# A change to a kernel

A Trainium2 kernel in raw Bass. Each change is traced through the code before it is run; then its result is given, and at the end why.

## The inputs

From the reference program:

~~~python
kernel_name = 'mk_decoder_preln_d1_seqx_r4_a67b9c'
~~~

The reference program's inputs, by name, type and shape:

~~~text
x: float32 [16, 256, 256]
ctx_1024: float32 [16, 256, 256]
L0_attn_wq: float32 [256, 256]
L0_attn_bq: float32 [256]
L0_attn_wk: float32 [256, 256]
L0_attn_bk: float32 [256]
L0_attn_wv: float32 [256, 256]
L0_attn_bv: float32 [256]
L0_attn_wo: float32 [256, 256]
L0_attn_bo: float32 [256]
L0_attn_freq_filter: float32 [16, 16]
L0_attn_phase_shift: float32 [16, 16]
L0_attn_ln_gamma: float32 [256]
L0_attn_ln_beta: float32 [256]
L0_xattn_Wi: float32 [256, 256]
L0_xattn_bi: float32 [256]
L0_xattn_Wg: float32 [256, 256]
L0_xattn_bg: float32 [256]
L0_xattn_A: float32 [256, 256]
L0_xattn_Bm: float32 [256, 256]
L0_xattn_Wo: float32 [256, 256]
L0_xattn_bo: float32 [256]
L0_xattn_decay: float32 [1, 16, 1]
L0_ffn_gate_w: float32 [8, 256]
L0_ffn_we_gate: float32 [8, 256, 256]
L0_ffn_we_up: float32 [8, 256, 256]
L0_ffn_we_down: float32 [8, 256, 256]
L0_ffn_ws_gate: float32 [512, 256]
L0_ffn_ws_up: float32 [512, 256]
L0_ffn_ws_down: float32 [256, 512]
~~~

## The kernel

This version passes the check below. Parts that the changes do not touch are left out, as marked.

~~~python
from contextlib import ExitStack
import numpy as np
import concourse.bass as bass
from concourse import mybir
P = 128
B, S, E = 16, 256, 256
KB = E // P
SB = S // P
NF = S // 2
HEADS = 16
EPS = 1e-5
F32 = mybir.dt.float32
# ... lines 13 to 37 left out
    last = 1.0 - 2.0 * (f % 2)
# ... lines 39 to 60 left out
CH = 16
UP = 2.0 ** 14
# ... lines 63 to 65 left out
def build(nc, a, out):
    ctx = ExitStack()
    with ctx:
        def sb(name, shape, dt=F32, stack=ctx):
            return stack.enter_context(nc.sbuf_tensor(name, shape, dt))
        def sem(name, stack=ctx):
            return stack.enter_context(nc.semaphore(name))
        bank = [ctx.enter_context(nc.psum_tensor(f"bank{i}", [P, 512], F32)) for i in range(8)]
        resid = sb("resid", [P, B, SB, E])
        tok2 = sb("tok2", [P, B * SB * E])
        tok3 = sb("tok3", [P, B * SB * E])
        ln_x = tok2[:, :].rearrange("p (b k e) -> p b k e", b=B, k=SB)
        gate_all = tok2[:, :].rearrange("p (k b s) -> p k b s", k=KB, b=B)
        inp_all = tok3[:, :].rearrange("p (k b s) -> p k b s", k=KB, b=B)
        mhalf = sb("mhalf", [P, 2])
        w = {name: sb(name, [P, KB, E]) for name in ("wi_t", "wg_t", "a_t", "bm_t", "wxo_t")}
        w["ws_gate_t"] = sb("ws_gate_t", [P, KB, NSH * P])
        w["ws_up_t"] = sb("ws_up_t", [P, KB, NSH * P])
        w["ws_down_t"] = sb("ws_down_t", [P, NSH, E])
        w["gate_t"] = sb("gate_t", [P, KB, NEXP])
        cols = {name: sb("col_" + name, [P, KB]) for name in ("bi", "bg", "decay")}
# ... lines 87 to 101 stand in the diff
        @block.sync
        def _(sp):
            sp.dma_start(out.rearrange("b (k p) e -> p b k e", p=P), resid[:, :, :, :]).then_inc(done, 16)
            sp.wait_ge(done, 16)
def dump_states(nc, out, states, sem):
    done = sem("dumped")
    with nc.Block() as block:
        @block.sync
        def _(sp):
            for k in range(KB):
# ... lines 112 to 118 stand in the diff
            return sb_(name, shape, dt, ctx)
        def sem(name):
            return sem_(name, ctx)
# ... lines 122 to 124 left out
        fwd = sb("fwd", [P, SB, 2 * NF])
        inv = sb("inv", [P, 2, S])
        minus0 = sb("minus0", [P, NF])
        evens = sb("evens", [P, 2 * NF])
        rows = sb("rows", [1, 2 * NF])
        cols = sb("cols", [P, 2])
# ... lines 131 to 146 stand in the diff
        mv1 = sb("mv1", [P, SB, 2])
        ve1 = sb("ve1", [P, SB])
        rstd1 = sb("rstd1", [P, SB])
        xn = sb("xn", [P, SB, E])
        fxt = sb("fxt", [P, KB, 2 * NF])
# ... lines 152 to 156 left out
        pn = sb("pn", [1, E])
        em = sb("em", [P, E])
        en = sb("en", [1, E])
# ... lines 160 to 165 stand in the diff
        st2 = sb("st2", [P, SB, 6])
        mv2 = sb("mv2", [P, SB, 2])
        ve2 = sb("ve2", [P, SB])
        rstd2 = sb("rstd2", [P, SB])
        waited = sem("waited")
        loaded = sem("weights_loaded")
        rows_loaded = sem("rows_loaded")
# ... lines 173 to 175 left out
        scaled = sem("filter_applied")
        ln1_stats, ln1_aggr, ln1_ve, ln1_rstd = sem("ln1_stats"), sem("ln1_aggr"), sem("ln1_ve"), sem("ln1_rstd")
        xn_ready, xn_saved = sem("xn_ready"), sem("xn_saved")
# ... lines 179 to 184 stand in the diff
        def kxm(w):
            return w.rearrange("(k p) n -> p k n", p=P)
        def bcast(v, n):
            return v.rearrange("(o n) -> o n", o=1).broadcast_to([n, v.shape[0]])
        later = sem("later_loaded")
        zeros_ready, zero_stored = sem("zeros_ready"), sem("zero_stored")
        zeros = sb("zeros", [P, 8 * E])
        NLOAD = 10
        def program(body, eng):
            body(0, front=True, back=False, ahead=True)
            with eng.Fori(1, B - 1) as i:
                body(i, front=True, back=True, ahead=True)
            body(B - 1, front=True, back=True, ahead=False)
            body(B, front=False, back=True, ahead=False)
        with nc.Block() as block:
            @block.sync
            def _(sp):
                sp.dma_start(resid[:, 0], a["x"][0].rearrange("(k p) e -> p k e", p=P)).then_inc(x_loaded, 16)
# ... lines 203 to 209 left out
                sp.dma_start(evens[:, :], a["evens"]).then_inc(loaded, 16)
                sp.dma_start(rows[:, :], a["rows"]).then_inc(loaded, 16)
                sp.dma_start(cols[:, :], a["cols"]).then_inc(loaded, 16)
                with sp.Fori(1, B) as i:
                    sp.wait_ge(x_loaded, i * 16)
                    sp.dma_start(resid[:, i], a["x"].rearrange("b (k p) e -> p b k e", p=P)[:, i]).then_inc(x_loaded, 16)
                for k in range(KB):
                    sp.dma_start(ctx_all[:, k], a["ctx_t"].rearrange("b p k s -> k p b s")[k]).then_inc(later, 16)
                for name, tile in later_w.items():
                    sp.dma_start(tile[:, :, :], kxm(a[name])).then_inc(later, 16)
# ... lines 220 to 232 stand in the diff
                nc.gpsimd.memset(mhalf[:, :], -0.5).then_inc(fixed, 1)
                nc.gpsimd.memset(ones3[:, :], 1.0).then_inc(fixed, 1)
                nc.gpsimd.memset(one[:, :], 1.0).then_inc(fixed, 1)
                pool.wait_ge(fixed, 3)
                def deviation1(i):
                    pool.wait_ge(ln1_aggr, (i + 1) * 2)
                    pool.sem_inc(waited, 1)
                    nc.gpsimd.tensor_scalar(ve1[:, :], mv1[:, :, 1], EPS, None, ALU.add).then_inc(ln1_ve, 1)
                    pool.wait_ge(ln1_ve, i + 1)
                    nc.gpsimd.tensor_tensor(rstd1[:, :], ve1[:, :], mhalf[:, :], ALU.pow).then_inc(ln1_rstd, 1)
                def body(i, front, back, ahead):
                    if front:
                        pool.wait_ge(xn_ready, (i + 1) * 2)
                        nc.gpsimd.tensor_copy(ln_x[:, i], xn[:, :, :]).then_inc(xn_saved, 1)
                    if ahead:
                        deviation1(i + 1)
                    if back:
                        j = i - 1
                        nc.gpsimd.tensor_tensor(resid[:, j], resid[:, j], beta[:, :].rearrange("p (o e) -> p o e", o=1).broadcast_to([P, SB, E]), ALU.add).then_inc(bx_ready, 1)
                        pool.wait_ge(ln2_aggr, (j + 1) * 2)
                        pool.sem_inc(waited, 1)
                        nc.gpsimd.tensor_scalar(ve2[:, :], mv2[:, :, 1], EPS, None, ALU.add).then_inc(ln2_ve, 1)
# ... lines 255 to 261 stand in the diff
            def _(act):
                act.dma_start(gamma[:, :], bcast(a["ln_gamma"], P)).then_inc(rows_loaded, 16)
# ... lines 264 to 270 stand in the diff
                def body(i, front, back, ahead):
                    j = i - 1
                    if front:
# ... lines 274 to 276 left out
                        nc.scalar.activation(fxt[:, :, :].rearrange("p k f -> p (k f)"), bank[0][:, :], ACT.Copy).then_inc(fx_copied, 1)
                    if back:
                        act.wait_ge(a_done, j + 1)
                        nc.scalar.activation(em[:, :], bank[4][:, 0:E], ACT.Exp).then_inc(e_ready, 1)
                        nc.scalar.activation(en[:, :], bank[4][0:1, E:2 * E], ACT.Exp).then_inc(e_ready, 1)
# ... lines 282 to 292 left out
                    if back:
                        act.wait_ge(ot_done, j + 1)
                        act.wait_ge(rz_ready, j + 1)
                        for n in range(KB):
                            nc.scalar.activation(ot[:, n, :], bank[6][:, n * S:(n + 1) * S], ACT.Copy, scale=rz[:, n:n + 1]).then_inc(ot_ready, 1)
                    if front:
# ... lines 299 to 301 left out
                        nc.scalar.activation(vs[:, :, :].rearrange("p k f -> p (k f)"), bank[3][:, :], ACT.Copy).then_inc(v_copied, 1)
                program(body, act)
            @block.vector
            def _(dve):
# ... lines 306 to 312 stand in the diff
                nc.vector.tensor_copy(bias_hi[:, :], bias3[:, :]).then_inc(prep, 1)
                dve.wait_ge(prep, 3)
                nc.vector.tensor_tensor(bias_r[:, :], bias3[:, :], bias_hi[:, :], ALU.subtract).then_inc(prep, 1)
                dve.wait_ge(prep, 4)
                nc.vector.tensor_copy(bias_mid[:, :], bias_r[:, :]).then_inc(prep, 1)
                dve.wait_ge(prep, 5)
                nc.vector.tensor_tensor(bias3[:, :], bias_r[:, :], bias_mid[:, :], ALU.subtract).then_inc(prep, 1)
                dve.wait_ge(prep, 6)
                nc.vector.tensor_copy(bias_lo[:, :], bias3[:, :]).then_inc(prep, 1)
                dve.wait_ge(prep, 7)
                nc.vector.tensor_scalar(bias_r[:, :], bias_hi[:, :], eye3[:, 0:1], None, ALU.mult).then_inc(prep, 1)
                dve.wait_ge(prep, 8)
                nc.vector.scalar_tensor_tensor(bias_p[:, :], bias_mid[:, :], eye3[:, 1:2], bias_r[:, :], ALU.mult, ALU.add).then_inc(prep, 1)
                dve.wait_ge(prep, 9)
                nc.vector.scalar_tensor_tensor(bias_parts[:, :], bias_lo[:, :], eye3[:, 2:3], bias_p[:, :], ALU.mult, ALU.add).then_inc(prep, 1)
                for k in range(KB):
                    nc.vector.tensor_tensor(wqk[:, k, :], wqk[:, k, :], filt[:, :], ALU.mult).then_inc(scaled, 1)
                def layernorm1(i, first):
                    dve.wait_ge(x_loaded, (i + 1) * 16)
                    for k in range(SB):
                        nc.vector.bn_stats(st1[:, k, :], resid[:, i, k, :]).then_inc(ln1_stats, 1)
# ... lines 334 to 336 left out
                    dve.sem_inc(waited, 1)
                    for k in range(SB):
                        nc.vector.bn_aggr(mv1[:, k, :], st1[:, k, :]).then_inc(ln1_aggr, 1)
# ... lines 340 to 343 left out
                    for k in range(SB):
                        nc.vector.tensor_scalar(xn[:, k, :], resid[:, i, k, :], mv1[:, k, 0:1], rstd1[:, k:k + 1], ALU.subtract, ALU.mult).then_inc(xn_ready, 1)
                def body(i, front, back, ahead):
                    j = i - 1
                    if front:
                        dve.wait_ge(sq_done, i * 2 + 2)
                        nc.vector.scalar_tensor_tensor(mag[:, :], sqs[:, :], cols[:, 1:2], sqc[:, :], ALU.mult, ALU.add).then_inc(mag_done, 1)
                        if back:
                            dve.wait_ge(p_ready, 2 * i)
                        nc.vector.tensor_tensor(p2[0:1, E:2 * E], sqs[0:1, 0:E], sqs[0:1, E:2 * E], ALU.mult).then_inc(p2_done, 1)
                        dve.wait_ge(mag_done, i + 1)
                        nc.vector.tensor_tensor(p2[:, 0:E], mag[:, 0:E], mag[:, E:2 * E], ALU.mult).then_inc(p2_done, 1)
                    if back:
# ... lines 357 to 366 stand in the diff
                        dve.wait_ge(h_ready, j + 2)
                        for k in range(SB):
                            nc.vector.bn_stats(st2[:, k, :], hh[:, k, :]).then_inc(ln2_stats, 1)
                        dve.wait_ge(ln2_stats, j * 2 + 2)
                        dve.sem_inc(waited, 1)
                        for k in range(SB):
                            nc.vector.bn_aggr(mv2[:, k, :], st2[:, k, :]).then_inc(ln2_aggr, 1)
                        dve.wait_ge(ln2_aggr, j * 2 + 2)
                        for k in range(SB):
                            nc.vector.scalar_tensor_tensor(tt[:, k, :], hh[:, k, :], mv2[:, k, 0:1], gamma[:, :], ALU.subtract, ALU.mult).then_inc(t_ready, 1)
                        dve.wait_ge(t_ready, j * 2 + 2)
                        dve.wait_ge(ln2_rstd, j + 1)
                        dve.wait_ge(bx_ready, j + 1)
                        for k in range(SB):
                            nc.vector.scalar_tensor_tensor(resid[:, j, k, :], tt[:, k, :], rstd2[:, k:k + 1], resid[:, j, k, :], ALU.mult, ALU.add).then_inc(x2_ready, 1)
                        dve.wait_ge(x2_ready, j * 2 + 2)
                layernorm1(0, True)
                program(body, dve)
# ... lines 385 to 391 stand in the diff
                    j = i - 1
                    if front:
# ... lines 394 to 396 left out
                        for m in range(KB):
                            for k in range(SB):
                                last = nc.tensor.matmul(bank[0][:, m * S:(m + 1) * S], xn[:, k, m * P:(m + 1) * P], fwd[:, k, :], start=(k == 0), stop=(k == SB - 1))
                        last.then_inc(dft_done, 1)
                    if back:
                        pe.wait_ge(p_ready, j * 2 + 2)
                        nc.tensor.matmul(bank[4][:, 0:E], minus0[:, :], pm[:, :], start=True, stop=False)
                        nc.tensor.matmul(bank[4][:, 0:E], rows[:, 0:NF], pn[:, :], start=False, stop=True)
                        nc.tensor.matmul(bank[4][0:1, E:2 * E], cols[:, 0:1], pm[:, :], start=True, stop=True).then_inc(a_done, 1)
                    if front:
# ... lines 407 to 409 left out
                        for f in range(2):
                            for k in range(KB):
                                last = nc.tensor.matmul(bank[1 + f][:, :], fxt[:, k, f * P:(f + 1) * P], wqk[:, k, :], start=(k == 0), stop=(k == KB - 1 and f == 1))
                            if f == 0:
                                nc.tensor.matmul(bank[1][:, :], dc3[:, :], bias_parts[:, 0:2 * E], start=False, stop=True)
                        last.then_inc(qk_done, 1)
                    if back:
# ... lines 417 to 426 stand in the diff
                            last = nc.tensor.matmul(bank[3][:, f * E:(f + 1) * E], fxt[:, k, f * P:(f + 1) * P], wv[:, k, :], start=(k == 0), stop=(k == KB - 1 and f == 1))
                        if f == 0:
                            last = nc.tensor.matmul(bank[3][:, 0:E], dc3[:, :], bias_parts[:, 2 * E:3 * E], start=False, stop=True)
# ... lines 430 to 434 left out
                    if back:
                        pe.wait_ge(g_ready, j + 1)
                        for n in range(KB):
# ... lines 438 to 443 stand in the diff
                        pe.wait_ge(ot_ready, j * 2 + 2)
                        pe.wait_ge(h_ready, j + 1)
                        for s in range(SB):
                            for k in range(KB):
                                nc.tensor.matmul(bank[7][:, s * E:(s + 1) * E], ot[:, k, s * P:(s + 1) * P], wo[:, k, :], start=(k == 0), stop=False)
                            last = nc.tensor.matmul(bank[7][:, s * E:(s + 1) * E], ones3[:, :], bias_parts[:, 3 * E:4 * E], start=False, stop=True)
                        last.then_inc(y_done, 1)
                program(body, pe)
def recurrence_inputs(nc, sb_, sem_, bank, resid, gate_all, inp_all, mhalf, w, cols, ident):
    ctx = ExitStack()
    with ctx:
        def sb(name, shape, dt=F32):
            return sb_(name, shape, dt, ctx)
        def sem(name):
            return sem_(name, ctx)
        st = sb("st", [P, SB, 6])
        mv = sb("mv", [P, SB, 2])
        ve = sb("ve", [P, SB])
        rstd = sb("rstd", [P, SB])
        xq = sb("xq", [P, SB, E])
        decay = sb("decay_row", [P, KB, S])
        ones = sb("ones_row", [P, S])
        hbg = sb("hbg", [P, KB])
        sq = sb("sq", [P, KB, S])
        sums = sb("sums", [P, KB, S])
        ret = sb("ret", [P, KB, S])
        th = sb("th", [P, KB, S])
        waited = sem("waited2")
        fixed, halved = sem("ones_ready"), sem("rows_ready")
        ln_stats, ln_aggr, ln_ve, ln_rstd = sem("q_stats"), sem("q_aggr"), sem("q_ve"), sem("q_rstd")
        xq_ready, xt_done, sq_ready, sums_ready, ret_ready = sem("xq_ready"), sem("xt_done"), sem("sq_ready"), sem("sums_ready"), sem("ret_ready")
        inp_done, inp_ready, z_done, th_ready, gate_ready = sem("inp_done"), sem("inp_ready"), sem("z_done"), sem("th_ready"), sem("gate_ready")
        def program(body, eng):
# ... lines 477 to 484 left out
            body(B + 2, (3,))
        with nc.Block() as block:
            @block.gpsimd
            def _(pool):
                nc.gpsimd.memset(ones[:, :], 1.0).then_inc(fixed, 1)
                def body(i, stages):
                    if 0 in stages:
                        if 1 in stages:
                            pool.wait_ge(sums_ready, i * 2)
                        nc.gpsimd.tensor_tensor(sq[:, :, :], inp_all[:, :, i, :], inp_all[:, :, i, :], ALU.mult).then_inc(sq_ready, 1)
                        pool.wait_ge(ln_aggr, i * 2 + 2)
                        pool.sem_inc(waited, 1)
                        nc.gpsimd.tensor_scalar(ve[:, :], mv[:, :, 1], EPS, None, ALU.add).then_inc(ln_ve, 1)
                        pool.wait_ge(ln_ve, i + 1)
                        nc.gpsimd.tensor_tensor(rstd[:, :], ve[:, :], mhalf[:, :], ALU.pow).then_inc(ln_rstd, 1)
                program(body, pool)
            @block.vector
            def _(dve):
                dve.wait_ge(fixed, 1)
                for k in range(KB):
                    nc.vector.tensor_scalar(decay[:, k, :], ones[:, :], cols["decay"][:, k:k + 1], None, ALU.mult).then_inc(halved, 1)
                nc.vector.tensor_scalar(hbg[:, :], cols["bg"][:, :], 0.5, None, ALU.mult).then_inc(halved, 1)
                dve.wait_ge(halved, 3)
                def body(i, stages):
# ... lines 509 to 514 stand in the diff
                        if 2 in stages:
# ... lines 516 to 525 stand in the diff
                        for k in range(KB):
                            nc.vector.tensor_tensor_scan(sums[:, k, :], decay[:, k, :], sq[:, k, :], 0.0, ALU.mult, ALU.add).then_inc(sums_ready, 1)
                        dve.wait_ge(ln_rstd, i + 1)
                        for k in range(SB):
                            nc.vector.tensor_scalar(xq[:, k, :], resid[:, i, k, :], mv[:, k, 0:1], rstd[:, k:k + 1], ALU.subtract, ALU.mult).then_inc(xq_ready, 1)
                    if 3 in stages:
                        dve.wait_ge(th_ready, i * 2 - 4)
                        nc.vector.tensor_scalar(gate_all[:, :, i - 3, :], th[:, :, :], 0.5 * UP, 0.5 * UP, ALU.mult, ALU.add).then_inc(gate_ready, 1)
                program(body, dve)
            @block.scalar
            def _(act):
                act.wait_ge(halved, 3)
                def body(i, stages):
                    if 2 in stages:
                        act.wait_ge(inp_done, i - 1)
                        act.sem_inc(waited, 1)
                        for n in range(KB):
                            nc.scalar.activation(inp_all[:, n, i - 2, :], bank[1][:, n * S:(n + 1) * S], ACT.Identity, bias=cols["bi"][:, n:n + 1]).then_inc(inp_ready, 1)
                    if 3 in stages:
                        act.wait_ge(z_done, i - 2)
                        if not isinstance(i, int) or i > 3:
                            act.wait_ge(gate_ready, i - 3)
                        for n in range(KB):
                            nc.scalar.activation(th[:, n, :], bank[2][:, n * S:(n + 1) * S], ACT.Tanh, bias=hbg[:, n:n + 1], scale=0.5).then_inc(th_ready, 1)
                program(body, act)
# ... lines 551 to 564 stand in the diff
                            pe.wait_ge(inp_ready, i * 2 - 4)
                        for n in range(KB):
# ... lines 567 to 572 stand in the diff
                            pe.wait_ge(th_ready, i * 2 - 6)
                        for n in range(KB):
                            for k in range(KB):
                                last = nc.tensor.matmul(bank[2][:, n * S:(n + 1) * S], w["wg_t"][:, k, n * P:(n + 1) * P], inp_all[:, k, i - 3, :], start=(k == 0), stop=(k == KB - 1))
                        last.then_inc(z_done, 1)
                program(body, pe)
def recurrence(nc, sb_, sem_, bank, gate_all, state_all, w):
    ctx = ExitStack()
    NCH = S // CH
    W = KB * B
    with ctx:
        def sb(name, shape, dt=F32):
            return sb_(name, shape, dt, ctx)
        def sem(name):
            return sem_(name, ctx)
# ... lines 588 to 593 stand in the diff
        rest = [sb(f"rest_chunk{q}", [P, CH, KB, B]) for q in range(2)]
        state = [sb(f"state_chunk{q}", [P, CH, KB, B]) for q in range(2)]
        blend = sb("blend", [P, KB, B])
        blend_hi = sb("blend_hi", [P, KB, B], F16)
        blend_lo = sb("blend_lo", [P, KB, B], F16)
        split = sem("a_split")
        hi_ready, lo_ready = sem("blend_hi_ready"), sem("blend_lo_ready")
        acc = [bank[3 + q][:, :].rearrange("p (t n b) -> p t n b", t=CH, n=KB) for q in range(2)]
        waited = sem("waited3")
        staged, step_staged, prodded = sem("chunk_staged"), sem("chunk_copied"), sem("prod_ready")
        blended, stepped, tanh_done, saved = sem("blended"), sem("stepped"), sem("tanh_done"), sem("states_saved")
# ... lines 605 to 610 left out
            chunk(NCH - 2, 0, True, False)
            chunk(NCH - 1, 1, False, False)
        with nc.Block() as block:
            @block.gpsimd
# ... lines 615 to 642 stand in the diff
                def pieces(q):
                    for t in range(0, CH, CH // 2):
                        for n in range(KB):
                            for lhs, rhs in ((w["bm_t"], inp[q]), (a_down, rest[q])):
                                for k in range(KB):
                                    first = t == 0 and n == 0 and k == 0 and lhs is not a_down
                                    yield nc.tensor.matmul(acc[q][:, t:t + CH // 2, n, :], lhs[:, k, n * P:(n + 1) * P], rhs[:, t:t + CH // 2, k, :],
                                                           start=first, stop=False, skip_group_check=True)
                pe.wait_ge(split, 6)
                pe.wait_ge(staged, 1)
                for _ in pieces(0):
                    pass
                def chunk(c, q, more, two):
                    ahead = pieces(1 - q) if more else iter(())
                    for t in range(CH):
                        for part, (ready, operand, count) in enumerate(((hi_ready, blend_hi, 3), (lo_ready, blend_lo, 2))):
                            pe.wait_ge(ready, c * CH + (t + 1))
# ... lines 660 to 664 left out
                        last.then_inc(stepped, 1)
                        if more:
                            if t == 0:
                                pe.wait_ge(staged, c + 2)
# ... lines 669 to 671 left out
            def _(dve):
                nc.vector.tensor_scalar(a_down[:, :, :], w["a_t"][:, :, :], 1.0 / UP, None, ALU.mult).then_inc(split, 1)
# ... lines 674 to 681 left out
                def flat(ap):
                    return ap.rearrange("p k b -> p (k b)")
                def chunk(c, q, more, two):
# ... lines 685 to 691 stand in the diff
                        dve.wait_ge(blended, c * CH + (t + 1))
                        nc.vector.tensor_tensor(flat(blend_lo[:, :, :]), flat(blend[:, :, :]), flat(blend_hi[:, :, :]), ALU.subtract).then_inc(lo_ready, 1)
                program(chunk, dve)
            @block.scalar
            def _(act):
                act.wait_ge(zeroed, 1)
                act.sem_inc(tanh_done, 1)
                def chunk(c, q, more, two):
                    for t in range(CH):
                        if t == 0:
                            act.wait_ge(saved, c + 1)
# ... lines 703 to 719 stand in the diff
            return sb_(name, shape, dt, ctx)
# ... lines 721 to 726 stand in the diff
        rstd = sb("rstd3", [P, SB])
# ... lines 728 to 734 stand in the diff
            body(0, (0,))
            body(1, (0, 1))
            body(2, (0, 1, 2))
            body(3, (0, 1, 2, 3))
            with eng.Fori(4, B) as i:
                body(i, (0, 1, 2, 3))
            body(B, (1, 2, 3))
            body(B + 1, (2, 3))
            body(B + 2, (3,))
        def flat(ap):
            return ap.rearrange("p k s -> p (k s)")
        with nc.Block() as block:
# ... lines 747 to 762 stand in the diff
                def body(i, stages):
                    if 0 in stages:
# ... lines 765 to 770 stand in the diff
                            act.wait_ge(lg_done, i - 2)
                        nc.scalar.activation(flat(xt[:, :, :]), bank[1][:, :], ACT.Copy).then_inc(xt_ready, 1)
                        nc.scalar.activation(state_all[:, :, i - 2, :], bank[1][:, :].rearrange("p (k s) -> p k s", k=KB), ACT.Copy).then_inc(xt_ready, 1)
                program(body, act)
            @block.vector
            def _(dve):
# ... lines 777 to 783 stand in the diff
                        for k in range(SB):
                            nc.vector.bn_stats(st[:, k, :], resid[:, i - 1, k, :]).then_inc(ln_stats, 1)
                        dve.wait_ge(ln_stats, i * 2)
                        dve.sem_inc(waited, 1)
                        for k in range(SB):
                            nc.vector.bn_aggr(mv[:, k, :], st[:, k, :]).then_inc(ln_aggr, 1)
                    if 3 in stages:
                        dve.wait_ge(lg_done, i - 2)
                        nc.vector.tensor_copy(logits[:, bass.ts(i - 3, SB), :].rearrange("p s e -> p (s e)"), bank[2][:, 0:SB * NEXP]).then_inc(lg_ready, 1)
                    if 1 in stages:
                        dve.wait_ge(ln_rstd, i)
                        if 2 in stages:
                            dve.wait_ge(xt_done, i - 1)
                            dve.wait_ge(xf_saved, i - 1)
                        for k in range(SB):
                            nc.vector.tensor_scalar(xf[:, k, :], resid[:, i - 1, k, :], mv[:, k, 0:1], rstd[:, k:k + 1], ALU.subtract, ALU.mult).then_inc(xf_ready, 1)
                program(body, dve)
            @block.tensor
            def _(pe):
                def body(i, stages):
                    if 1 in stages:
                        pe.wait_ge(st_ready, i)
                        if 2 in stages:
# ... lines 807 to 813 stand in the diff
                        if 3 in stages:
                            pe.wait_ge(xt_ready, i * 2 - 4)
                        for k in range(KB):
                            for s in range(SB):
                                last = nc.tensor.transpose(bank[1][:, k * S + s * P:k * S + (s + 1) * P], xf[:, s, k * P:(k + 1) * P], ident[:, :])
                        last.then_inc(xt_done, 1)
                    if 3 in stages:
                        pe.wait_ge(xt_ready, i * 2 - 4)
                        if not isinstance(i, int) or i > 3:
# ... lines 823 to 828 left out
def route_and_share(nc, a, sb_, sem_, bank, resid, rows_all, xt_all, w, logits, slot, share, dispatched):
    ctx = ExitStack()
    with ctx:
        def sb(name, shape, dt=F32):
            return sb_(name, shape, dt, ctx)
        def sem(name):
            return sem_(name, ctx)
# ... lines 836 to 876 left out
        with nc.Block() as block:
# ... lines 878 to 932 left out
            def _(dve):
# ... lines 934 to 985 left out
                def body(i, up, down):
                    for h in range(2):
                        if up:
                            dve.wait_ge(th_ready, i * 2 + (h + 1))
                            v.scalar_tensor_tensor(flat(ga[h][:, :, :]), flat(th[h][:, :, :]), 1.0, bank[3 + h][:, :], ALU.add, ALU.mult).then_inc(ga_ready, 1)
                        if down and h == 0:
                            dve.wait_ge(down_done, i)
                            v.tensor_tensor(flat(resid[:, i - 1]), bank[7][:, :], flat(resid[:, i - 1]), ALU.add).then_inc(added, 1)
                        if up:
                            dve.wait_ge(ga_ready, i * 2 + (h + 1))
                            v.scalar_tensor_tensor(flat(hid[h][:, :, :]), flat(ga[h][:, :, :]), 0.5, bank[5 + h][:, :], ALU.mult, ALU.mult).then_inc(hid_ready, 1)
                program(body, dve)
def routed_experts(nc, a, sb_, sem_, bank, ident, dispatched, expert_out):
    ctx = ExitStack()
    with ctx:
        def sb(name, shape, dt=F32):
            return sb_(name, shape, dt, ctx)
        def sem(name):
            return sem_(name, ctx)
# ... lines 1005 to 1016 left out
        xt_done, xt_ready, up_done, th_ready = sem("et_done"), sem("et_ready"), sem("eup_done"), sem("eth_ready")
# ... lines 1018 to 1030 left out
        with nc.Block() as block:
            @block.sync
            def _(sp):
# ... lines 1034 to 1037 left out
                def body(turn, j):
# ... lines 1039 to 1045 left out
                    if not (first and j < 2):
                        sp.wait_ge(xt_done, g - 1)
                    sp.dma_start(xd[j % 2][:, :, :], slots(dispatched)[:, g]).then_inc(x_loaded[j % 2], 16)
                program(body, sp)
            @block.tensor
            def _(pe):
# ... lines 1052 to 1055 left out
                def transposes(turn, j):
# ... lines 1057 to 1064 left out
                    last.then_inc(xt_done, 1)
# ... lines 1066 to 1106 left out
            def _(act):
                def move_in(g, q, first):
                    act.wait_ge(xt_done, g + 1)
                    if not first:
                        act.wait_ge(up_done, g - 1)
                    nc.scalar.activation(flat(xt[q][:, :, :]), bank[0 + 7 * q][:, :], ACT.Copy).then_inc(xt_ready, 1)
                move_in(0, 0, True)
                def run(turn, more):
                    start = isinstance(turn, int) and turn == 0
                    for j in range(PAIR):
# ... lines 1117 to 1123 left out
                        if not (start and j == 0):
# ... lines 1125 to 1128 left out
                            nc.scalar.activation(flat(yo[1 - q][:, :, :]), bank[5 + 1 - q][:, :], ACT.Copy).then_inc(y_ready, 1)
                            act.wait_ge(y_ready, g)
                            act.dma_start(slots(expert_out[0:NSLOT, :])[:, g - 1], yo[1 - q][:, :, :]).then_inc(stored[1 - q], 16)
# ... lines 1132 to 1154 left out
def combine(nc, sb_, sem_, resid, slot, share, expert_out, out):
    ctx = ExitStack()
    with ctx:
        NBUF = 4
        rows = [[sb_(f"picked_rows{k}{q}", [P, E], F32, ctx) for q in range(NBUF)] for k in range(2)]
# ... lines 1160 to 1216 left out
~~~

## The check

Each version is built for the chip and then run in the instruction-level simulator with its race detector on. The run must end, and the outputs must be finite and agree with the reference within bounds. A version can fail by a data race, a semaphore race, a deadlock, NaN or inf, wrong values, a read of memory that it has not written, or a refusal by the build. The simulator fills memory that was never written with NaN and refuses most reads of bytes that still belong to an earlier tile.

## Change 1, to the kernel above

~~~diff
--- before.py
+++ after.py
@@ -87,15 +87,16 @@
         ident = sb("ident", [P, P])
         dispatched = nc.dram_tensor("dispatched", (NSLOT, E), F32, kind="Internal").ap()
         expert_out = nc.dram_tensor("expert_out", (NSLOT + P, E), F32, kind="Internal").ap()
-        bxo = sb("bxo", [P, E])
-        attention(nc, a, sb, sem, bank, resid, ln_x, mhalf, inp_all, w, cols, ident, bxo, dispatched, expert_out)
+        ones3 = sb("ones3", [3, P], BF16)
+        bias_parts = sb("bias_parts", [3, 5 * E], BF16)
+        attention(nc, a, sb, sem, bank, resid, ln_x, mhalf, inp_all, w, cols, ident, ones3, bias_parts, dispatched, expert_out)
         if DEBUG == "attn":
             return dump(nc, out, resid, sem)
         recurrence_inputs(nc, sb, sem, bank, resid, gate_all, inp_all, mhalf, w, cols, ident)
         recurrence(nc, sb, sem, bank, gate_all, inp_all, w)
         if DEBUG == "scan":
             return dump_states(nc, out, inp_all, sem)
-        ffn(nc, a, sb, sem, bank, resid, ln_x, inp_all, mhalf, out, w, ident, bxo, dispatched, expert_out)
+        ffn(nc, a, sb, sem, bank, resid, ln_x, inp_all, mhalf, out, w, ident, ones3, bias_parts, dispatched, expert_out)
 def dump(nc, out, resid, sem):
     done = sem("dumped")
     with nc.Block() as block:
@@ -112,7 +113,7 @@
                 sp.dma_start(out.rearrange("b s e -> (b s e)").rearrange("(k p n) -> k p n", k=KB, p=P)[k],
                              states[:, k].rearrange("p b s -> p (b s)")).then_inc(done, 16)
             sp.wait_ge(done, 32)
-def attention(nc, a, sb_, sem_, bank, resid, ln_x, mhalf, ctx_all, later_w, later_cols, ident, bxo, dispatched, expert_out):
+def attention(nc, a, sb_, sem_, bank, resid, ln_x, mhalf, ctx_all, later_w, later_cols, ident, ones3, bias_parts, dispatched, expert_out):
     ctx = ExitStack()
     with ctx:
         def sb(name, shape, dt=F32):
@@ -131,16 +132,14 @@
         gamma = sb("gamma", [P, E])
         beta = sb("beta", [P, E])
         filt = sb("filt", [P, 2 * E])
-        bias3 = sb("bias3", [3, 4 * E])
-        bias_hi = sb("bias_hi", [3, 4 * E], BF16)
-        bias_mid = sb("bias_mid", [3, 4 * E], BF16)
-        bias_lo = sb("bias_lo", [3, 4 * E], BF16)
-        bias_r = sb("bias_r", [3, 4 * E])
-        bias_p = sb("bias_p", [3, 4 * E])
-        bias_parts = sb("bias_parts", [3, 4 * E], BF16)
+        bias3 = sb("bias3", [3, 5 * E])
+        bias_hi = sb("bias_hi", [3, 5 * E], BF16)
+        bias_mid = sb("bias_mid", [3, 5 * E], BF16)
+        bias_lo = sb("bias_lo", [3, 5 * E], BF16)
+        bias_r = sb("bias_r", [3, 5 * E])
+        bias_p = sb("bias_p", [3, 5 * E])
         dc3f = sb("dc3f", [3, P])
         dc3 = sb("dc3", [3, P], BF16)
-        ones3 = sb("ones3", [3, P], BF16)
         eye3 = sb("eye3", [3, 3])
         one = sb("one", [1, 1])
         st1 = sb("st1", [P, SB, 6])
@@ -160,6 +159,7 @@
         vs = sb("vs", [P, 2, E])
         gs = sb("gs", [P, 2, E])
         rz = sb("rz", [P, KB])
+        zrow = sb("zrow", [1, E])
         ot = sb("ot", [P, KB, S])
         hh = sb("hh", [P, SB, E])
         tt = sb("tt", [P, SB, E])
@@ -179,6 +179,7 @@
         dft_done, fx_copied, qk_done, v_done, v_copied = sem("dft_done"), sem("fx_copied"), sem("qk_done"), sem("v_done"), sem("v_copied")
         sq_done, mag_done, p2_done, p_ready, a_done = sem("sq_done"), sem("mag_done"), sem("p2_done"), sem("p_ready"), sem("a_done")
         e_ready, A_done, g_ready, rz_ready = sem("e_ready"), sem("A_done"), sem("g_ready"), sem("rz_ready")
+        zrow_ready, z_turned = sem("zrow_ready"), sem("z_turned")
         ot_done, ot_ready, y_done, h_ready = sem("ot_done"), sem("ot_ready"), sem("y_done"), sem("h_ready")
         ln2_stats, ln2_aggr, ln2_ve, ln2_rstd = sem("ln2_stats"), sem("ln2_aggr"), sem("ln2_ve"), sem("ln2_rstd")
         bx_ready, t_ready, x2_ready = sem("bx_ready"), sem("t_ready"), sem("x2_ready")
@@ -220,13 +221,12 @@
                 for name, tile in later_cols.items():
                     sp.dma_start(tile[:, :], a[name].rearrange("(k p) -> p k", p=P), allow_slow_non_contiguous=True).then_inc(later, 16)
                 sp.dma_start(ident[:, :], a["ident"]).then_inc(later, 16)
-                sp.dma_start(bxo[:, :], bcast(a["bxo"], P)).then_inc(later, 16)
                 sp.wait_ge(zeros_ready, 1)
                 with sp.Fori(0, NSLOT // (P * 8)) as r:
                     sp.dma_start(dispatched.rearrange("(r p j) e -> p r (j e)", p=P, j=8)[:, r, :], zeros[:, :]).then_inc(zero_stored, 16)
                 sp.dma_start(expert_out[NSLOT:NSLOT + P, :], zeros[:, 0:E]).then_inc(zero_stored, 16)
                 sp.wait_ge(zero_stored, 16 * (NSLOT // (P * 8) + 1))
-                sp.wait_ge(later, 16 * (KB + len(later_w) + len(later_cols) + 2))
+                sp.wait_ge(later, 16 * (KB + len(later_w) + len(later_cols) + 1))
             @block.gpsimd
             def _(pool):
                 nc.gpsimd.memset(zeros[:, :], 0.0).then_inc(zeros_ready, 1)
@@ -255,7 +255,7 @@
                         pool.wait_ge(ln2_ve, j + 1)
                         nc.gpsimd.tensor_tensor(rstd2[:, :], ve2[:, :], mhalf[:, :], ALU.pow).then_inc(ln2_rstd, 1)
                 pool.wait_ge(loaded, 16 * NLOAD)
-                pool.wait_ge(rows_loaded, 16 * NLOAD)
+                pool.wait_ge(rows_loaded, 16 * (NLOAD + 1))
                 deviation1(0)
                 program(body, pool)
             @block.scalar
@@ -264,7 +264,7 @@
                 act.dma_start(beta[:, :], bcast(a["ln_beta"], P)).then_inc(rows_loaded, 16)
                 for h in range(2):
                     act.dma_start(filt[:, h * E:(h + 1) * E], bcast(a["freq_filter"], P)).then_inc(rows_loaded, 16)
-                for n, v in enumerate(("bq", "bk", "bv", "bo")):
+                for n, v in enumerate(("bq", "bk", "bv", "bo", "bxo")):
                     act.dma_start(bias3[:, n * E:(n + 1) * E], bcast(a[v], 3)).then_inc(rows_loaded, 16)
                 act.dma_start(dc3f[:, :], a["dc3"]).then_inc(rows_loaded, 16)
                 act.dma_start(eye3[:, :], a["eye3"]).then_inc(rows_loaded, 16)
@@ -306,7 +306,7 @@
                 dve.sem_inc(h_ready, 1)
                 dve.wait_ge(fixed, 3)
                 dve.wait_ge(loaded, 16 * NLOAD)
-                dve.wait_ge(rows_loaded, 16 * NLOAD)
+                dve.wait_ge(rows_loaded, 16 * (NLOAD + 1))
                 nc.vector.tensor_tensor(bias3[:, 0:2 * E], bias3[:, 0:2 * E], filt[0:3, :], ALU.mult).then_inc(prep, 1)
                 nc.vector.tensor_copy(dc3[:, :], dc3f[:, :]).then_inc(prep, 1)
                 dve.wait_ge(prep, 2)
@@ -357,10 +357,12 @@
                         dve.wait_ge(A_done, j + 1)
                         dve.wait_ge(v_copied, j + 1)
                         nc.vector.tensor_tensor(gs[:, :, :].rearrange("p k f -> p (k f)"), bank[5][:, :], vs[:, :, :].rearrange("p k f -> p (k f)"), ALU.mult).then_inc(g_ready, 1)
-                        nc.vector.reciprocal(rz[:, :], bank[4][:, 0:KB]).then_inc(rz_ready, 1)
+                        nc.vector.tensor_copy(zrow[:, :], bank[5][0:1, 0:E]).then_inc(zrow_ready, 1)
                     if ahead:
                         layernorm1(i + 1, False)
                     if back:
+                        dve.wait_ge(z_turned, j + 1)
+                        nc.vector.reciprocal(rz[:, :], bank[4][:, 0:KB]).then_inc(rz_ready, 1)
                         dve.wait_ge(y_done, j + 1)
                         dve.wait_ge(xn_saved, j + 1)
                         nc.vector.tensor_tensor(hh[:, :, :].rearrange("p k e -> p (k e)"), bank[7][:, :], ln_x[:, j].rearrange("p k e -> p (k e)"), ALU.add).then_inc(h_ready, 1)
@@ -385,7 +387,7 @@
             @block.tensor
             def _(pe):
                 pe.wait_ge(loaded, 16 * NLOAD)
-                pe.wait_ge(rows_loaded, 16 * NLOAD)
+                pe.wait_ge(rows_loaded, 16 * (NLOAD + 1))
                 pe.wait_ge(prep, 10)
                 pe.wait_ge(scaled, KB)
                 def body(i, front, back, ahead):
@@ -417,10 +419,7 @@
                         pe.wait_ge(e_ready, j * 2 + 2)
                         for h in range(2):
                             nc.tensor.matmul(bank[5][:, h * E:(h + 1) * E], evens[:, h * NF:(h + 1) * NF], em[:, :], start=True, stop=False)
-                            nc.tensor.matmul(bank[5][:, h * E:(h + 1) * E], rows[:, NF:2 * NF], en[:, :], start=False, stop=True)
-                        for n in range(KB):
-                            nc.tensor.matmul(bank[4][:, n:n + 1], em[:, n * P:(n + 1) * P], evens[:, 0:1], start=True, stop=False)
-                            last = nc.tensor.matmul(bank[4][:, n:n + 1], en[:, n * P:(n + 1) * P], one[:, :], start=False, stop=True)
+                            last = nc.tensor.matmul(bank[5][:, h * E:(h + 1) * E], rows[:, NF:2 * NF], en[:, :], start=False, stop=True)
                         last.then_inc(A_done, 1)
                     def v_half(f):
                         for k in range(KB):
@@ -438,6 +437,11 @@
                             for f in range(2):
                                 last = nc.tensor.matmul(bank[6][:, n * S:(n + 1) * S], gs[:, f, n * P:(n + 1) * P], inv[:, f, :], start=(f == 0), stop=(f == 1))
                         last.then_inc(ot_done, 1)
+                        pe.wait_ge(zrow_ready, j + 1)
+                        pe.sem_inc(waited, 1)
+                        for n in range(KB):
+                            last = nc.tensor.transpose(bank[4][:, n:n + 1], zrow[:, n * P:(n + 1) * P], one[:, :])
+                        last.then_inc(z_turned, 1)
                     if front:
                         v_half(1).then_inc(v_done, 1)
                     if back:
@@ -509,6 +513,10 @@
                     if 0 in stages:
                         for k in range(SB):
                             nc.vector.bn_stats(st[:, k, :], resid[:, i, k, :]).then_inc(ln_stats, 1)
+                        dve.wait_ge(ln_stats, i * 2 + 2)
+                        dve.sem_inc(waited, 1)
+                        for k in range(SB):
+                            nc.vector.bn_aggr(mv[:, k, :], st[:, k, :]).then_inc(ln_aggr, 1)
                     if 1 in stages:
                         dve.wait_ge(xt_done, i)
                         dve.wait_ge(sums_ready, i * 2)
@@ -516,10 +524,6 @@
                             dve.wait_ge(inp_done, i - 1)
                         nc.vector.tensor_tensor(ret[:, :, :].rearrange("p k s -> p (k s)"), bank[0][:, :], sums[:, :, :].rearrange("p k s -> p (k s)"), ALU.mult).then_inc(ret_ready, 1)
                     if 0 in stages:
-                        dve.wait_ge(ln_stats, i * 2 + 2)
-                        dve.sem_inc(waited, 1)
-                        for k in range(SB):
-                            nc.vector.bn_aggr(mv[:, k, :], st[:, k, :]).then_inc(ln_aggr, 1)
                         dve.wait_ge(sq_ready, i + 1)
                         if 1 in stages:
                             dve.wait_ge(ret_ready, i)
@@ -551,14 +555,6 @@
             @block.tensor
             def _(pe):
                 def body(i, stages):
-                    if 1 in stages:
-                        pe.wait_ge(xq_ready, i * 2)
-                        if 2 in stages:
-                            pe.wait_ge(ret_ready, i - 1)
-                        for k in range(KB):
-                            for s in range(SB):
-                                last = nc.tensor.transpose(bank[0][:, k * S + s * P:k * S + (s + 1) * P], xq[:, s, k * P:(k + 1) * P], ident[:, :])
-                        last.then_inc(xt_done, 1)
                     if 2 in stages:
                         pe.wait_ge(ret_ready, i - 1)
                         if 3 in stages:
@@ -567,6 +563,12 @@
                             for k in range(KB):
                                 last = nc.tensor.matmul(bank[1][:, n * S:(n + 1) * S], w["wi_t"][:, k, n * P:(n + 1) * P], ret[:, k, :], start=(k == 0), stop=(k == KB - 1))
                         last.then_inc(inp_done, 1)
+                    if 1 in stages:
+                        pe.wait_ge(xq_ready, i * 2)
+                        for k in range(KB):
+                            for s in range(SB):
+                                last = nc.tensor.transpose(bank[0][:, k * S + s * P:k * S + (s + 1) * P], xq[:, s, k * P:(k + 1) * P], ident[:, :])
+                        last.then_inc(xt_done, 1)
                     if 3 in stages:
                         pe.wait_ge(inp_ready, i * 2 - 4)
                         if not isinstance(i, int) or i > 3:
@@ -588,6 +590,8 @@
         gate = [sb(f"gate_chunk{q}", [P, CH, KB, B]) for q in range(2)]
         inp = [sb(f"inp_chunk{q}", [P, CH, KB, B]) for q in range(2)]
         prod = sb("prod_chunk", [P, CH, KB, B])
+        gate_next = sb("gate_next", [P, CH, KB, B])
+        gated = sem("gates_ready")
         a_down = sb("a_down", [P, KB, E])
         a_rest = [sb(f"a_rest{i}", [P, KB, E]) for i in range(2)]
         a_part = [sb(f"a_part{i}", [P, KB, E], BF16) for i in range(3)]
@@ -615,28 +619,35 @@
             def _(pool):
                 def stage(c, q):
                     for k in range(KB):
-                        nc.gpsimd.tensor_copy(gate[q][:, :, k, :], gate_all[:, k, :, bass.ts(c, CH)].rearrange("p b t -> p t b")).then_inc(step_staged, 1)
+                        nc.gpsimd.tensor_copy(gate_next[:, :, k, :], gate_all[:, k, :, bass.ts(c, CH)].rearrange("p b t -> p t b")).then_inc(step_staged, 1)
                         nc.gpsimd.tensor_copy(inp[q][:, :, k, :], state_all[:, k, :, bass.ts(c, CH)].rearrange("p b t -> p t b")).then_inc(step_staged, 1)
                     pool.wait_ge(step_staged, c * 4 + 4)
                     pool.sem_inc(waited, 1)
-                    nc.gpsimd.tensor_scalar(prod[:, :, :, :], gate[q][:, :, :, :], -1.0, UP, ALU.mult, ALU.add).then_inc(prodded, 1)
+                    nc.gpsimd.tensor_scalar(prod[:, :, :, :], gate_next[:, :, :, :], -1.0, UP, ALU.mult, ALU.add).then_inc(prodded, 1)
                     pool.wait_ge(prodded, c + 1)
                     nc.gpsimd.tensor_tensor(rest[q][:, :, :, :], inp[q][:, :, :, :], prod[:, :, :, :], ALU.mult).then_inc(staged, 1)
+                def gates(q):
+                    nc.gpsimd.tensor_copy(gate[q][:, :, :, :], gate_next[:, :, :, :]).then_inc(gated, 1)
                 nc.gpsimd.memset(state[1][:, CH - 1], 0.0).then_inc(zeroed, 1)
                 for _ in range(2):
                     pool.sem_inc(saved, 1)
-                stage(0, 0)
-                stage(1, 1)
+                for q in range(2):
+                    stage(q, q)
+                    gates(q)
                 def chunk(c, q, more, two):
+                    if two:
+                        pool.wait_ge(stepped, c * CH + 1)
+                        pool.sem_inc(waited, 1)
+                        stage(c + 2, q)
                     pool.wait_ge(tanh_done, c * CH + (CH + 1))
                     pool.sem_inc(waited, 1)
+                    if two:
+                        gates(q)
                     for k in range(KB):
                         last = nc.gpsimd.tensor_copy(state_all[:, k, :, bass.ts(c, CH)].rearrange("p b t -> p t b"), state[q][:, :, k, :])
                         if k < KB - 1:
                             last.then_inc(waited, 1)
                     last.then_inc(saved, 1)
-                    if two:
-                        stage(c + 2, q)
                 program(chunk, pool)
             @block.tensor
             def _(pe):
@@ -685,7 +696,7 @@
                     for t in range(CH):
                         before = state[q][:, t - 1] if t else state[1 - q][:, CH - 1]
                         if t == 0:
-                            dve.wait_ge(staged, c + 1)
+                            dve.wait_ge(gated, c + 1)
                         dve.wait_ge(tanh_done, c * CH + (t + 1))
                         nc.vector.tensor_tensor(flat(blend_hi[:, :, :]), flat(gate[q][:, t]), flat(before), ALU.mult).then_inc(hi_ready, 1)
                         nc.vector.tensor_tensor(flat(blend[:, :, :]), flat(gate[q][:, t]), flat(before), ALU.mult).then_inc(blended, 1)
@@ -703,17 +714,17 @@
                         act.wait_ge(stepped, c * CH + (t + 1))
                         nc.scalar.activation(state[q][:, t].rearrange("p k b -> p (k b)"), acc[q][:, t].rearrange("p n b -> p (n b)"), ACT.Tanh).then_inc(tanh_done, 1)
                 program(chunk, act)
-def ffn(nc, a, sb, sem, bank, resid, rows_all, state_all, mhalf, out, w, ident, bxo, dispatched, expert_out):
+def ffn(nc, a, sb, sem, bank, resid, rows_all, state_all, mhalf, out, w, ident, ones3, bias_parts, dispatched, expert_out):
     ctx = ExitStack()
     with ctx:
         logits = sb("logits", [P, NT, NEXP], F32, ctx)
         slot = [sb(f"slot_rank{k}", [P, NT], U32, ctx) for k in range(2)]
         share = [sb(f"share_rank{k}", [P, NT], F32, ctx) for k in range(2)]
-        project_states(nc, sb, sem, bank, resid, rows_all, state_all, mhalf, w, ident, bxo, logits)
+        project_states(nc, sb, sem, bank, resid, rows_all, state_all, mhalf, w, ident, ones3, bias_parts, logits)
         route_and_share(nc, a, sb, sem, bank, resid, rows_all, state_all, w, logits, slot, share, dispatched)
         routed_experts(nc, a, sb, sem, bank, ident, dispatched, expert_out)
         combine(nc, sb, sem, resid, slot, share, expert_out, out)
-def project_states(nc, sb_, sem_, bank, resid, rows_all, state_all, mhalf, w, ident, bxo, logits):
+def project_states(nc, sb_, sem_, bank, resid, rows_all, state_all, mhalf, w, ident, ones3, bias_parts, logits):
     ctx = ExitStack()
     with ctx:
         def sb(name, shape, dt=F32):
@@ -721,6 +732,7 @@
         def sem(name):
             return sem_(name, ctx)
         stt = sb("states_tile", [P, KB, S])
+        bxo_parts = bias_parts[:, 4 * E:5 * E]
         st = sb("st3", [P, SB, 6])
         mv = sb("mv3", [P, SB, 2])
         ve = sb("ve3", [P, SB])
@@ -728,7 +740,7 @@
         xf = sb("xf", [P, SB, E])
         xt = sb("xt", [P, KB, S])
         waited = sem("waited4")
-        st_ready, y_done, x_ready, bx_ready = sem("st_ready"), sem("yx_done"), sem("x3_ready"), sem("bxo_added")
+        st_ready, y_done, x_ready = sem("st_ready"), sem("yx_done"), sem("x3_ready")
         ln_stats, ln_aggr, ln_ve, ln_rstd = sem("f_stats"), sem("f_aggr"), sem("f_ve"), sem("f_rstd")
         xf_ready, xf_saved, xt_done, xt_ready, lg_done, lg_ready = sem("xf_ready"), sem("xf_saved"), sem("xft_done"), sem("xft_ready"), sem("logits_done"), sem("logits_ready")
         def program(body, eng):
@@ -747,16 +759,12 @@
             @block.gpsimd
             def _(pool):
                 def body(i, stages):
-                    if 0 in stages:
-                        nc.gpsimd.tensor_tensor(resid[:, i], resid[:, i], bxo[:, :].rearrange("p (o e) -> p o e", o=1).broadcast_to([P, SB, E]), ALU.add).then_inc(bx_ready, 1)
                     if 1 in stages:
                         pool.wait_ge(ln_aggr, i * 2)
                         pool.sem_inc(waited, 1)
                         nc.gpsimd.tensor_scalar(ve[:, :], mv[:, :, 1], EPS, None, ALU.add).then_inc(ln_ve, 1)
                         pool.wait_ge(ln_ve, i)
                         nc.gpsimd.tensor_tensor(rstd[:, :], ve[:, :], mhalf[:, :], ALU.pow).then_inc(ln_rstd, 1)
-                        pool.wait_ge(xf_ready, i * 2)
-                        nc.gpsimd.tensor_copy(rows_all[:, i - 1], xf[:, :, :]).then_inc(xf_saved, 1)
                 program(body, pool)
             @block.scalar
             def _(act):
@@ -765,6 +773,10 @@
                         if 1 in stages:
                             act.wait_ge(y_done, i)
                         nc.scalar.activation(stt[:, :, :], state_all[:, :, i, :], ACT.Copy).then_inc(st_ready, 1)
+                    if 1 in stages:
+                        act.wait_ge(xf_ready, i * 2)
+                        act.sem_inc(waited, 1)
+                        nc.scalar.activation(rows_all[:, i - 1], xf[:, :, :], ACT.Copy).then_inc(xf_saved, 1)
                     if 2 in stages:
                         act.wait_ge(xt_done, i - 1)
                         if 3 in stages:
@@ -777,7 +789,6 @@
                 def body(i, stages):
                     if 1 in stages:
                         dve.wait_ge(y_done, i)
-                        dve.wait_ge(bx_ready, i)
                         nc.vector.tensor_tensor(flat(resid[:, i - 1]), bank[0][:, :], flat(resid[:, i - 1]), ALU.add).then_inc(x_ready, 1)
                         dve.wait_ge(x_ready, i)
                         dve.sem_inc(waited, 1)
@@ -807,7 +818,8 @@
                             pe.wait_ge(x_ready, i - 1)
                         for s in range(SB):
                             for k in range(KB):
-                                last = nc.tensor.matmul(bank[0][:, s * E:(s + 1) * E], stt[:, k, s * P:(s + 1) * P], w["wxo_t"][:, k, :], start=(k == 0), stop=(k == KB - 1))
+                                nc.tensor.matmul(bank[0][:, s * E:(s + 1) * E], stt[:, k, s * P:(s + 1) * P], w["wxo_t"][:, k, :], start=(k == 0), stop=False)
+                            last = nc.tensor.matmul(bank[0][:, s * E:(s + 1) * E], ones3[:, :], bxo_parts[:, :], start=False, stop=True)
                         last.then_inc(y_done, 1)
                     if 2 in stages:
                         pe.wait_ge(xf_ready, i * 2 - 2)
~~~

### Trace

1. Hunks in order.
- `build`: `bxo` goes; `ones3` and `bias_parts` [3, 5E] BF16 move to the outer scope.
- Attention buffers: the bias tiles widen from 4E to 5E; `zrow` [1, E] and semaphores `zrow_ready`, `z_turned` are new.
- Loads: one fewer `later` increment, one more `rows_loaded` increment, with the wait counts edited.
- DVE attention: the row copy from bank 5 is new, and the reciprocal moves after `layernorm1`.
- PE attention: the column-sum matmuls into bank 4 go; transposes of `zrow` into bank 4 arrive.
- `recurrence_inputs`: `bn_aggr` moves earlier; PE stage 2 precedes stage 1, and one `ret_ready` wait goes.
- `recurrence`: `gate_next`, `gated` and `gates(q)` are new; `stage(c + 2, q)` moves to the chunk's start.
- `project_states`: bxo enters through a matmul on bank 0; the `rows_all` copy moves from Pool to ACT.

2. Load counts. ACT issues gamma, beta, two filt, five biases, dc3f and eye3: 2+2+5+2 = 11, which is `NLOAD + 1`, and the three printed waits all say so. `later` has KB context loads, the weights, the cols and ident, so `+ 1` is right.

3. Bias split. `bias3[:, 0:2 * E]` alone is scaled by filt. Columns 4E:5E hold bxo raw, and the prep chain covers full width. All parts are written before the attention block ends, and the outer scope keeps them alive for `bxo_parts`. Ones [3,128] times parts [3,256] gives hi+mid+lo, a legal BF16 matmul into fp32 PSUM, in the form used for bank 7.

4. Space. The attention phase grows by bias3, r and p at 1024 each (3072), hi/mid/lo at 512 each (1536), parts 512 and zrow 1024, less bxo 1024: 5120 bytes. The visible outer tensors are near 124 KB. The attention tiles, with usual sizes for the hidden ones, add about 79 KB, against roughly 213 KB usable. The exact total cannot be formed because tile lines are left out. Later phases grow by 2560+256-1024 = 1792, plus 2048 for `gate_next`.

5. Is the value in `zrow` the old column sum? The old form was em times `evens[:, 0:1]` plus en times `one`. Row 0 of bank 5's first half is `evens[:, 0]` times em plus `rows[0, NF]` times en. It is equal if `rows[0, NF]` is 1, the Nyquist sign at position 0. The table's construction is left out; the natural value of that entry is 1. The transpose takes [1,128] with a [1,1] identity to [128,1], fp32, which is legal. `one` is set before `fixed` 3, which DVE waits on before the prep that PE waits on.

6. Does bank 4 or 5 collide? PE waited `e_ready` 2j+2 before writing bank 5, so ACT's reads of bank 4 are over. The transposes follow `zrow_ready` j+1. DVE's reciprocal waits `z_turned` j+1. The next bank 4 write by PE follows `ot_ready` 2j+2, and ACT gave that only after `rz_ready` j+1. The next bank 5 write follows PE's own `zrow_ready` wait, and the gs read precedes that copy on DVE. `zrow` is rewritten only after DVE has passed `z_turned` of the previous trip.

7. Could the later reciprocal deadlock? For i=1, DVE does gs, zrow, layernorm1(2), then waits `z_turned` 1. PE needs `g_ready` 1 and `zrow_ready` 1, both issued before the layernorm. Pool gives rstd after `ln1_aggr`, with no wait on rz ahead of it. Lines 340 to 343 are left out; the xn they protect is read by the DFT, issued earlier in PE's body. At i=B there is no layernorm, and the same chain closes.

8. `recurrence_inputs`: `bn_aggr(i)` overwrites `mv` before the `xt_done` wait. Pool's read for i-1 ended before `ln_rstd` i, which DVE waited on in the previous body. The xq(i-1) reads of `mv` and `rstd` are DVE's own, and bn_stats(i), whose completion is waited on through `ln_stats` 2i+2, comes after them. The recurrence uses the same inference: `blend_lo` reads `blend_hi` behind a wait on `blended` alone. Pool's new rstd write follows `ln_aggr`, so it is covered too.

9. PE order there. Transposes into bank 0 lose their `ret_ready` i-1 wait, but stage 2 in the same body waits it first for i=2..B. At i=1 nothing has read bank 0. Body B+1 has no stage 1. For i=4, inp needs `ret_ready` 3 from DVE body 3; then `xt_done` 4 frees DVE's body 4. No cycle arises.

10. `recurrence`, the early stage. In chunk 0, Pool waits `stepped` 1 and writes inp[0], rest[0] for chunk 2. PE read those in `pieces(0)` before the first step, so in-order matmul completion covers them. In chunk 5 the 32 pieces for q=1 are issued in chunk 4 ahead of step 5*16+1; the draining lines are partly hidden, and 16 steps of two would fit. Acc bank writes stay on PE.

11. Gates. `gates(q)` follows `tanh_done` c*16+17, when all DVE reads of gate[q] in chunk c are done. It gives `gated` c+3; DVE at chunk c+2 waits exactly `gated` c+3. Initial copies give 1 and 2 for chunks 0 and 1. ACT's `saved` c+1 still matches: start 2, one per chunk. For the stages in the chunk loop `staged` now comes earlier, so PE's c+2 wait for them cannot stall longer. The stage reads columns c+2 of `state_all` while copies write columns c: disjoint.

12. Is `gate_next` overwritten while still read? `gates(0)` reads it, and `stage(1, 1)` writes it next on Pool with no wait. In the chunk loop, gates for c+2 precede stage(c+3) with only state copies and a `stepped` wait that does not depend on that copy. This is a write after a read on one queue. The Trainium skill's GPSIMD Engine Reference says consecutive Pool instructions do not synchronise different cores, but each core finishes its own share before starting the next; both copies keep every partition on its own core. So the bytes are safe on the chip. A detector that wants a semaphore even for this case would object; an explicit `dve.wait_ge(ret_ready, i)` before the scan hints at such care. But `x2_ready` is also waited where `h_ready` would already cover it, so surplus waits are a habit here.

13. `project_states`. ACT body i waits `xf_ready` 2i from DVE i, which needs `y_done` i from PE i, which needs `st_ready` i from ACT i-1. PE stage 2 needs `xt_ready` 2i-4 from ACT i-1. For i=B+2 ACT has only stage 3, with no new wait. DVE rewrites xf after `xf_saved` i-1, now ACT's increment. `rows_all` [P, SB, E] matches xf. Removing `bx_ready` leaves DVE alone on resid. In bank 0, stop moves to the bias matmul and `last` is that matmul.

14. Weighing. Counts, banks and cycles close. The riskiest new access is Pool's rewrite of `gate_next` right behind the read in `gates`, closed by per-core order on matching partitions rather than by a wait. The next doubts are the unseen `rows[0, NF]` and the space total. The forecast is a pass, with a data race on `gate_next` as the main alternative.

Verdict before the run: it passes the check (chance of passing: 66 in 100).

### Result

The version failed with a data race.

~~~text
RaceCondition: Single-core race (core 0)
WRITE(gate_next) without proper synchronization with prior op READ(gate_next) which is Pool instruction #162, but this WRITE is only synchronized with Pool instructions through #160.
Prior Instruction I-1062 :  PL TensorCopy out=[dt.float32@gate_chunk0_set:[[512, 128], [1, 512]]] in=[dt.float32@gate_next_set:[[512, 128], [1, 512]]]  update:S[gates_ready]++1
Current Instruction I-1063 :  PL TensorCopy out=[dt.float32@gate_next_set:[[512, 128], [32, 16], [1, 16]]] in=[dt.float32@tok2_set+16:[[8192, 128], [1, 16], [256, 16]]]  update:S[chunk_copied]++1
~~~

## Trying a fix

Steps 12 and 14 named this pair: Pool #162 is `gates(0)` reading `gate_next`, and I-1063 is the first copy of `stage(1, 1)`, synchronised only through #160, the `prodded` instruction. Every `stage` after the first needs a wait on `gated`; the chunk loop repeats the slip.

~~~diff
--- before.py
+++ after.py
@@ -633,8 +633,11 @@
                     pool.sem_inc(saved, 1)
                 for q in range(2):
+                    if q:
+                        pool.wait_ge(gated, q)
                     stage(q, q)
                     gates(q)
                 def chunk(c, q, more, two):
                     if two:
+                        pool.wait_ge(gated, c + 2)
                         pool.wait_ge(stepped, c * CH + 1)
                         pool.sem_inc(waited, 1)
~~~

Before chunk c's stage, the prologue and earlier chunks have raised `gated` exactly c + 2 times, all on Pool, so the new waits can be met and cover every read of `gate_next`. They add no bytes. The remaining risk is a second fault hidden by this one, such as the early rewrite of `inp` and `rest`, or the unseen `rows` table. A pass is clearly likelier. Chance of passing: 85 in 100.

The patched version passed the check.

The run confirms that the two waits on `gated`, before the second preamble stage and before each stage in the chunk loop, satisfy the check; the patched version was not run on a chip. They are real completion waits, so they cure the ordering and keep the change whole. Neither wait was tested alone.

## Why change 1 failed

The rule, taken from the message, is that for this race detector program order on one Pool queue does not by itself order a write after a read; a wait or an explicit drain has to cover the reader's completion, the wait directly, through a later compute instruction or through another engine that waited for it. Before the change the gates had no shared staging buffer: `stage` copied straight into `gate[q]`, rewritten behind `tanh_done`. On the chip, by the GPSIMD page's per-core account, the bytes were likely safe even without the wait; no run shows it.

The trace in hindsight. Step 12 saw the access and its missing wait, but closed it by the per-core account of the chip. The check asked about is the simulator's race detector, and the forecast rested on this detector granting same-queue order, although step 12 said that it might not and step 14 kept the race as the main alternative.

Printed code pointed the other way: Pool waits on `step_staged` before its own `tensor_scalar`, and on `prodded` before the `tensor_tensor` that reads `prod`. Those cover reads after writes. For a write after a read, the old `stage` rewrote `prod` after the `rest[q]` instruction had read it, with the wait on `step_staged` for c * 4 + 4, which counts later copies of the same queue, standing between. No wait that counts the read in `gates`, or a later Pool instruction, lay between that read and the rewrite.

Step 12 set aside the DVE wait on `ret_ready` by citing `x2_ready`, an analogy that proves nothing. Step 10's count of 32 pieces is also wrong: 2 halves × 2 × 2 operands × 2 gives 16.

To carry over. When a Pool change inserts a shared staging buffer that one instruction reads and a later one rewrites, look for a wait on the reader's completion, on a later compute instruction of that queue, or on another engine that waited for it, or for an explicit drain, before the rewrite; core-local safety on the chip does not satisfy this race detector.
